# A change to a kernel

A Trainium2 kernel in Tile for eight cores. Each change is traced through the code before it is run; then its result is given, and at the end why.

## The inputs

From the reference program:

~~~python
kernel_name = 'mk_adaln_d2_jaxref_r8_ca90e5'
~~~

The reference program's inputs, by name, type and shape, before any split over the cores:

~~~text
L0_attn_hidden_states: bfloat16 [8, 256, 128]
L0_attn_Wq: bfloat16 [128, 128]
L0_attn_bq: bfloat16 [128]
L0_attn_Wv: bfloat16 [128, 128]
L0_attn_bv: bfloat16 [128]
L0_attn_anomaly_matrix: bfloat16 [128, 128]
L0_ffn_router_w: bfloat16 [128, 8]
L0_ffn_router_b: bfloat16 [8]
L0_ffn_sw1: bfloat16 [128, 256]
L0_ffn_sb1: bfloat16 [256]
L0_ffn_sw2: bfloat16 [256, 128]
L0_ffn_sb2: bfloat16 [128]
L0_ffn_rw1: bfloat16 [8, 128, 256]
L0_ffn_rb1: bfloat16 [8, 256]
L0_ffn_rw2: bfloat16 [8, 256, 128]
L0_ffn_rb2: bfloat16 [8, 128]
L0_c: bfloat16 [8, 128]
L0_wmod: bfloat16 [128, 768]
L1_attn_Wq: bfloat16 [128, 128]
L1_attn_bq: bfloat16 [128]
L1_attn_Wk: bfloat16 [128, 128]
L1_attn_bk: bfloat16 [128]
L1_attn_Wv: bfloat16 [128, 128]
L1_attn_bv: bfloat16 [128]
L1_attn_temperature: bfloat16 [16, 1, 1]
L1_ffn_gate_w: bfloat16 [8, 128]
L1_ffn_w_gate: bfloat16 [8, 128, 176]
L1_ffn_w_up: bfloat16 [8, 128, 176]
L1_ffn_w_down: bfloat16 [8, 176, 128]
L1_ffn_sw_gate: bfloat16 [128, 176]
L1_ffn_sw_up: bfloat16 [128, 176]
L1_ffn_sw_down: bfloat16 [176, 128]
L1_ffn_shared_gate_w: bfloat16 [1, 128]
L1_c: bfloat16 [8, 128]
L1_wmod: bfloat16 [128, 768]
~~~

## The kernel

This version passes the check below. Lines that stand in the diff are not repeated here, as marked.

~~~python
import numpy as np
import concourse.tile as tile
from concourse import mybir
F32 = mybir.dt.float32
F16 = mybir.dt.float16
BF16 = mybir.dt.bfloat16
AF = mybir.ActivationFunctionType
# ... lines 8 to 15 stand in the diff
        "L0_c": (CORES, None),
        "L1_c": (CORES, None),
    }
def kernel(tc: tile.TileContext, ins: dict, outs: list) -> None:
# ... lines 20 to 270 stand in the diff
            e = sb.tile([128, 2, 8], F32, name="e" + nm)
            V.scalar_tensor_tensor(e[:], d[:], 1.0, den[:], op0=ALU.add, op1=ALU.mult)
            em = sb.tile([128, 2, 8], F32, name="em" + nm)
            V.tensor_tensor(em[:], e[:], msk[:], op=ALU.mult)
            z = sb.tile([128, 2, 1], F32, name="z" + nm)
            V.tensor_reduce(out=z[:, :, 0], in_=em[:] if renorm else e[:], op=ALU.add, axis=AX.X)
# ... lines 277 to 299 stand in the diff
            for c in range(2):
# ... lines 301 to 402 stand in the diff
            cc.remote_dma_broadcast_einops(every[:], mine[:], remote_sem=recv, repeat="R p f -> S p R f")
            cc.wait_inc(recv, 16, acquire=[every[:]])
        SP.dma_start(out=out.rearrange("r (p j) d -> p r (j d)", j=2), in_=every[:])
~~~

## The check

Each version is built for the chip and then run in the instruction-level simulator with its race detector on. The run must end, and the outputs must be finite and agree with the reference within bounds. A version can fail by a data race, a semaphore race, a deadlock, NaN or inf, wrong values, a read of memory that it has not written, or a refusal by the build. The simulator fills memory that was never written with NaN and refuses most reads of bytes that still belong to an earlier tile. Tile gives a tile its slot at its first write; tiles of one tag take their slots in the order in which the code first writes them, while other ready work may be reordered; a deadlock over slots is found when the kernel is built.

## Change 1, to the kernel above

~~~diff
--- before.py
+++ after.py
@@ -8,8 +8,6 @@
 ALU = mybir.AluOpType
 AX = mybir.AxisListType
 CORES = ("core_a", "core_b", "hbm")
-NC_ = 8
-E0, E1 = 8, 8
 def input_shard_spec():
     return {
         "L0_attn_hidden_states": (CORES, None, None),
@@ -20,251 +18,241 @@
     nc = tc.nc
     V, S, T, G, SP = nc.vector, nc.scalar, nc.tensor, nc.gpsimd, nc.sync
     out = outs[0]
-    cst = np.zeros((128, 132), np.float32)
+    cst = np.zeros((128, 260), np.float32)
     cst[:, :128] = np.eye(128)
     for j in range(4):
         cst[:, 128 + j] = ((np.arange(128) % 32) // 8 == j).astype(np.float32)
+    cst[:16, 132:260] = (np.arange(128)[None, :] // 8 == np.arange(16)[:, None]).astype(np.float32)
     cst_d = nc.inline_tensor(cst, name="cst")
     with tc.sbuf_pool(name="sb", bufs=1) as sb, tc.sbuf_pool(name="wk", bufs=3) as wk, tc.psum_pool(
         name="ps", bufs=2
     ) as ps:
-        def bank(tag, shape, dt=F32, bufs=None):
-            t = ps.tile(shape, dt, tag=tag, name=tag) if bufs is None else ps.tile(shape, dt, tag=tag, name=tag, bufs=bufs)
-            return t
-        def A(shape, dt=F32, bufs=4):
-            return bank("a", shape, dt, bufs)
+        def A(shape, dt=F32):
+            return ps.tile(shape, dt, tag="a", name="a", bufs=5)
         def B(shape, dt=F32):
-            return bank("b", shape, dt, 2)
-        def C(shape, dt=F32):
-            return bank("c", shape, dt, 2)
-        x_sb = sb.tile([128, 2, 128], BF16, name="x_sb")
-        SP.dma_start(out=x_sb[:], in_=ins["L0_attn_hidden_states"][0].rearrange("(p j) d -> p j d", j=2))
-        ccol = sb.tile([128, 2], BF16, name="ccol")
-        S.dma_start(out=ccol[:, 0:1], in_=ins["L0_c"][:, :].rearrange("o p -> p o"))
-        S.dma_start(out=ccol[:, 1:2], in_=ins["L1_c"][:, :].rearrange("o p -> p o"))
-        cs = sb.tile([128, 132], F32, name="cs")
-        SP.dma_start(out=cs[:], in_=cst_d[:, :])
-        ident = cs[:, 0:128]
-        wmod = sb.tile([128, 2, 768], BF16, name="wmod")
-        SP.dma_start(out=wmod[:, 0, :], in_=ins["L0_wmod"][:, :])
+            return ps.tile(shape, dt, tag="b", name="b", bufs=3)
+        S.preload_act_table_set("natural_log_exp_and_others")
         def load(name, shape, src, eng=SP, dt=BF16):
             t = sb.tile(shape, dt, name=name)
             eng.dma_start(out=t[:], in_=src)
             return t
+        def col(ap):
+            return ap.rearrange("(p o) -> p o", o=1)
+        def row(ap):
+            return ap.rearrange("(o p) -> o p", o=1)
+        c0 = load("c0", [128, 1], ins["L0_c"][:, :].rearrange("o p -> p o"))
+        x_sb = load("x_sb", [128, 2, 128], ins["L0_attn_hidden_states"][0].rearrange("(p j) d -> p j d", j=2))
+        wm0 = load("wm0", [128, 768], ins["L0_wmod"][:, :])
+        cs = load("cs", [128, 260], cst_d[:, :], dt=F32)
+        ident = cs[:, 0:128]
+        am0 = load("am0", [128, 128], ins["L0_attn_anomaly_matrix"][:, :])
         wq0 = load("wq0", [128, 128], ins["L0_attn_Wq"][:, :])
-        am0 = load("am0", [128, 128], ins["L0_attn_anomaly_matrix"][:, :])
         wv0 = load("wv0", [128, 128], ins["L0_attn_Wv"][:, :])
-        bq0 = load("bq0", [128, 1], ins["L0_attn_bq"][:].rearrange("(p o) -> p o", o=1), S)
-        bv0 = load("bv0", [1, 128], ins["L0_attn_bv"][:].rearrange("(o p) -> o p", o=1), S)
-        rows = sb.tile([27, 128], BF16, name="rows")
-        G.dma_start(out=rows[0:8, :], in_=ins["L1_ffn_gate_w"][:, :])
-        G.dma_start(out=rows[8:9, :], in_=ins["L1_ffn_shared_gate_w"][:, :])
-        G.dma_start(out=rows[9:25, :], in_=ins["L0_ffn_rb1"][:, :].rearrange("e (c h) -> (e c) h", c=2))
-        G.dma_start(out=rows[25:27, :], in_=ins["L0_ffn_sb1"][:].rearrange("(c h) -> c h", c=2))
-        rwr = load("rwr", [128, 8], ins["L0_ffn_router_w"][:, :], S)
-        rbr = load("rbr", [1, 8], ins["L0_ffn_router_b"][:].rearrange("(o p) -> o p", o=1), S)
-        b2 = sb.tile([9, 128], BF16, name="b2")
-        G.dma_start(out=b2[0:8, :], in_=ins["L0_ffn_rb2"][:, :])
-        G.dma_start(out=b2[8:9, :], in_=ins["L0_ffn_sb2"][:].rearrange("(o p) -> o p", o=1))
         w1 = sb.tile([128, 9, 256], BF16, name="w1")
         w2 = sb.tile([128, 9, 2, 128], BF16, name="w2")
         SP.dma_start(out=w1[:, 8, :], in_=ins["L0_ffn_sw1"][:, :])
+        SP.dma_start(out=w1[:, 0:8, :], in_=ins["L0_ffn_rw1"][:, :, :].rearrange("e d h -> d e h"))
         SP.dma_start(out=w2[:, 8, :, :], in_=ins["L0_ffn_sw2"][:, :].rearrange("(c p) d -> p c d", c=2))
-        SP.dma_start(out=w1[:, 0:8, :], in_=ins["L0_ffn_rw1"][:, :, :].rearrange("e d h -> d e h"))
         SP.dma_start(out=w2[:, 0:8, :, :], in_=ins["L0_ffn_rw2"][:, :, :].rearrange("e (c p) d -> p e c d", c=2))
-        SP.dma_start(out=wmod[:, 1, :], in_=ins["L1_wmod"][:, :])
+        wm1 = load("wm1", [128, 768], ins["L1_wmod"][:, :])
         wqkv = sb.tile([128, 384], BF16, name="wqkv")
-        brow = sb.tile([1, 384], BF16, name="brow")
         for i, n in enumerate(("k", "v", "q")):
             SP.dma_start(out=wqkv[:, i * 128 : (i + 1) * 128], in_=ins["L1_attn_W" + n][:, :])
-            SP.dma_start(out=brow[:, i * 128 : (i + 1) * 128], in_=ins["L1_attn_b" + n][:].rearrange("(o p) -> o p", o=1))
-        tcol = sb.tile([128, 1], BF16, name="tcol")
-        for d in range(8):
-            G.dma_start(out=tcol[d::8, :], in_=ins["L1_attn_temperature"][:, 0, :])
         wg = sb.tile([128, 9, 176], BF16, name="wg")
         wu = sb.tile([128, 9, 176], BF16, name="wu")
         wd = sb.tile([88, 9, 2, 128], BF16, name="wd")
         SP.dma_start(out=wg[:, 0:8, :], in_=ins["L1_ffn_w_gate"][:, :, :].rearrange("e d h -> d e h"))
+        SP.dma_start(out=wg[:, 8, :], in_=ins["L1_ffn_sw_gate"][:, :])
         SP.dma_start(out=wu[:, 0:8, :], in_=ins["L1_ffn_w_up"][:, :, :].rearrange("e d h -> d e h"))
+        SP.dma_start(out=wu[:, 8, :], in_=ins["L1_ffn_sw_up"][:, :])
         SP.dma_start(out=wd[:, 0:8, :, :], in_=ins["L1_ffn_w_down"][:, :, :].rearrange("e (c p) d -> p e c d", c=2))
-        SP.dma_start(out=wg[:, 8, :], in_=ins["L1_ffn_sw_gate"][:, :])
-        SP.dma_start(out=wu[:, 8, :], in_=ins["L1_ffn_sw_up"][:, :])
         SP.dma_start(out=wd[:, 8, :, :], in_=ins["L1_ffn_sw_down"][:, :].rearrange("(c p) d -> p c d", c=2))
-        S.preload_act_table_set("natural_log_exp_and_others")
+        bq0 = load("bq0", [128, 1], col(ins["L0_attn_bq"][:]), G)
+        bv0 = load("bv0", [1, 128], row(ins["L0_attn_bv"][:]), G)
+        rwr = load("rwr", [128, 8], ins["L0_ffn_router_w"][:, :], G)
+        rbr = load("rbr", [1, 8], row(ins["L0_ffn_router_b"][:]), G)
+        rows = sb.tile([27, 128], BF16, name="rows")
+        G.dma_start(out=rows[9:25, :], in_=ins["L0_ffn_rb1"][:, :].rearrange("e (c h) -> (e c) h", c=2))
+        G.dma_start(out=rows[25:27, :], in_=ins["L0_ffn_sb1"][:].rearrange("(c h) -> c h", c=2))
+        G.dma_start(out=rows[0:8, :], in_=ins["L1_ffn_gate_w"][:, :])
+        G.dma_start(out=rows[8:9, :], in_=ins["L1_ffn_shared_gate_w"][:, :])
+        b2 = sb.tile([9, 128], BF16, name="b2")
+        G.dma_start(out=b2[0:8, :], in_=ins["L0_ffn_rb2"][:, :])
+        G.dma_start(out=b2[8:9, :], in_=row(ins["L0_ffn_sb2"][:]))
+        c1 = load("c1", [128, 1], ins["L1_c"][:, :].rearrange("o p -> p o"), G)
+        temp = load("temp", [16, 1], ins["L1_attn_temperature"][:, 0, :], G)
+        brow = sb.tile([1, 384], BF16, name="brow")
+        for i, n in enumerate(("k", "v", "q")):
+            G.dma_start(out=brow[:, i * 128 : (i + 1) * 128], in_=row(ins["L1_attn_b" + n][:]))
         eps = sb.tile([128, 2], F32, name="eps")
         V.memset(eps[:, 0:1], 1e-5)
         V.memset(eps[:, 1:2], 1e-18)
-        ones16 = sb.tile([1, 256], F16, name="ones16")
-        V.memset(ones16[:], 1.0)
-        ones32 = sb.tile([1, 128], F32, name="ones32")
+        onesb = sb.tile([128, 256], BF16, name="onesb")
+        V.memset(onesb[:], 1.0)
+        o01 = sb.tile([128, 2, 2], F32, name="o01")
+        V.memset(o01[:, :, 0], 0.0)
+        V.memset(o01[:, :, 1], 1.0)
+        ones32 = sb.tile([128, 128], F32, name="ones32")
         V.memset(ones32[:], 1.0)
-        identb = sb.tile([128, 128], BF16, name="identb")
-        V.tensor_copy(identb[:], ident)
-        identh = sb.tile([128, 128], F16, name="identh")
-        V.tensor_copy(identh[:], ident)
-        sil = sb.tile([128, 2], F32, name="sil")
-        ex = sb.tile([128, 2], F32, name="ex")
-        S.activation(ex[:], ccol[:], AF.Exp, scale=-1.0)
-        V.tensor_scalar(ex[:], ex[:], 1.0, None, op0=ALU.add)
-        V.reciprocal(ex[:], ex[:])
-        V.tensor_tensor(sil[:], ex[:], ccol[:], op=ALU.mult)
-        shl = sb.tile([128, 2, 2], BF16, name="shl")
-        V.tensor_copy(shl[:, :, 0], sil[:])
-        V.tensor_tensor(shl[:, :, 1], sil[:], shl[:, :, 0], op=ALU.subtract)
-        sbc = sb.tile([128, 4, 128], BF16, name="sbc")
-        V.tensor_copy(sbc[:], shl[:].rearrange("p a b -> p (a b)").unsqueeze(2).to_broadcast([128, 4, 128]))
-        mb0 = A([128, 512])
-        for lo, hi, src in ((0, 384, 0), (384, 512, 640)):
-            for t in range(2):
-                T.matmul(mb0[:, lo:hi], sbc[:, t, :], wmod[:, 0, src : src + hi - lo], start=t == 0, stop=t == 1)
-        mod0 = sb.tile([128, 512], F32, name="mod0")
-        S.copy(mod0[:, 0:128], mb0[:, 0:128])
-        V.tensor_scalar(mod0[:, 128:256], mb0[:, 128:256], 1.0, None, op0=ALU.add)
-        mb1 = A([128, 256])
-        for lo, src in ((0, 256), (128, 640)):
-            for t in range(2):
-                T.matmul(mb1[:, lo : lo + 128], sbc[:, 2 + t, :], wmod[:, 1, src : src + 128], start=t == 0, stop=t == 1)
-        mc = C([128, 6])
-        for i, (l, k) in enumerate(((0, 3), (0, 4), (1, 0), (1, 1), (1, 3), (1, 4))):
-            for t in range(2):
-                T.matmul(mc[:, i : i + 1], wmod[:, l, k * 128 : (k + 1) * 128], shl[:, l, t : t + 1], start=t == 0, stop=t == 1)
-        mcol = sb.tile([128, 6], F32, name="mcol")
-        V.tensor_copy(mcol[:], mc[:])
-        for i in (1, 3, 5):
-            V.tensor_scalar(mcol[:, i : i + 1], mcol[:, i : i + 1], 1.0, None, op0=ALU.add)
-        gg = sb.tile([128, 2, 2, 128], F32, name="gg")
-        def clamp_gate(dst, src, n):
-            g = wk.tile([128, 256], F32, name="cg_g")
-            S.copy(g[:], src)
-            a = wk.tile([128, 256], F32, name="cg_a")
-            V.scalar_tensor_tensor(a[:], g[:], -1.0, g[:], op0=ALU.mult, op1=ALU.max)
-            V.tensor_scalar(a[:], a[:], 0.25, None, op0=ALU.max)
-            s = wk.tile([128, 256], F32, name="cg_s")
-            V.tensor_scalar(s[:], g[:], 0.0, 2.0, op0=ALU.is_ge, op1=ALU.mult)
-            V.scalar_tensor_tensor(dst, s[:], -1.0, a[:], op0=ALU.add, op1=ALU.mult)
-        clamp_gate(gg[:, 0, :, :].rearrange("p a b -> p (a b)"), mb0[:, 256:512], 0)
-        clamp_gate(gg[:, 1, :, :].rearrange("p a b -> p (a b)"), mb1[:], 1)
+        def warm(n, rhs, lhsT):
+            w = B([128, 256])
+            for _ in range(n):
+                T.matmul(w[:], lhsT, rhs, start=True, stop=True)
+        warm(14, onesb[:], onesb[:, 0:128])
+        def silu_bc(c, nm):
+            e = sb.tile([128, 1], F32, name="sl" + nm)
+            S.activation(e[:], c[:], AF.Exp, scale=-1.0)
+            V.tensor_scalar(e[:], e[:], 1.0, None, op0=ALU.add)
+            V.reciprocal(e[:], e[:])
+            V.tensor_tensor(e[:], e[:], c[:], op=ALU.mult)
+            hl = sb.tile([128, 2, 128], BF16, name="hl" + nm)
+            V.tensor_scalar(hl[:, 0, :], ones32[:], e[:, 0:1], None, op0=ALU.mult)
+            V.scalar_tensor_tensor(hl[:, 1, :], ones32[:], e[:, 0:1], hl[:, 0, :], op0=ALU.mult, op1=ALU.subtract)
+            return hl
+        def mod_cols(wm, hl, nm):
+            mc = B([128, 2, 2])
+            for i, k in enumerate((0, 1, 3, 4)):
+                for t in range(2):
+                    T.matmul(mc[:, i // 2, i % 2 : i % 2 + 1], wm[:, k * 128 : (k + 1) * 128], hl[:, t, 0:1], start=t == 0, stop=t == 1)
+            m = sb.tile([128, 2, 2], F32, name="mc" + nm)
+            V.tensor_tensor(m[:], mc[:], o01[:], op=ALU.add)
+            return m
+        def gates(wm, hl, nm):
+            mb = B([128, 2, 128])
+            for i, k in enumerate((2, 5)):
+                for t in range(2):
+                    T.matmul(mb[:, i, :], hl[:, t, :], wm[:, k * 128 : (k + 1) * 128], start=t == 0, stop=t == 1)
+            t = sb.tile([128, 2, 128], F32, name="gt" + nm)
+            V.tensor_scalar(t[:], mb[:], 0.0, 0.5, op0=ALU.is_ge, op1=ALU.subtract)
+            b = sb.tile([128, 2, 128], F32, name="gb" + nm)
+            V.scalar_tensor_tensor(b[:], mb[:], 4.0, t[:], op0=ALU.mult, op1=ALU.mult)
+            g = sb.tile([128, 2, 128], F32, name="gg" + nm)
+            V.scalar_tensor_tensor(g[:], b[:], 0.5, t[:], op0=ALU.max, op1=ALU.mult)
+            return g
+        def ln_T(x, nm):
+            st = wk.tile([128, 2, 6], F32, name="ln_st")
+            mv = sb.tile([128, 2, 2], F32, name="mv" + nm)
+            rs = sb.tile([128, 2], F32, name="rs" + nm)
+            for j in range(2):
+                V.bn_stats(st[:, j, :], x[:, j, :])
+            for j in range(2):
+                V.bn_aggr(mv[:, j, :], st[:, j, :])
+            S.activation(rs[:], mv[:, :, 1], AF.Ln, bias=eps[:, 0:1])
+            S.activation(rs[:], rs[:], AF.Exp, scale=-0.5)
+            xn = sb.tile([128, 2, 128], F32, name="xn" + nm)
+            tp = B([128, 256])
+            for j in range(2):
+                V.tensor_scalar(xn[:, j, :], x[:, j, :], mv[:, j, 0:1], rs[:, j : j + 1], op0=ALU.subtract, op1=ALU.mult)
+                T.transpose(tp[:, j * 128 : (j + 1) * 128], xn[:, j, :], ident)
+            return tp
+        hl0 = silu_bc(c0, "0")
+        tp = ln_T(x_sb, "a")
+        mc0 = mod_cols(wm0, hl0, "0")
+        isq = float(1.0 / np.sqrt(128.0))
         bps = B([128, 128])
         T.matmul(bps[:], am0[:], wq0[:], start=True, stop=True)
+        hT = sb.tile([128, 256], F32, name="hT")
+        V.tensor_scalar(hT[:], tp[:], mc0[:, 0, 1:2], mc0[:, 0, 0:1], op0=ALU.mult, op1=ALU.add)
+        sq = sb.tile([128, 256], F32, name="sq")
+        S.activation(sq[:], tp[:], AF.Square, scale=mc0[:, 0, 1:2], bias=mc0[:, 0, 0:1])
         bhl = sb.tile([128, 2, 128], BF16, name="bhl")
-        V.tensor_copy(bhl[:, 0, :], bps[:])
+        S.copy(bhl[:, 0, :], bps[:])
         V.tensor_tensor(bhl[:, 1, :], bps[:], bhl[:, 0, :], op=ALU.subtract)
-        gps = B([128, 129])
+        ssb = B([128, 256])
+        T.matmul(ssb[:], ones32[:], sq[:], start=True, stop=True)
+        gps = A([128, 129])
         for t in range(2):
             T.matmul(gps[:, 0:128], wq0[:], bhl[:, t, :], start=t == 0, stop=t == 1)
         for t in range(2):
             T.matmul(gps[:, 128:129], bhl[:, t, :], bq0[:], start=t == 0, stop=t == 1)
+        nb = sb.tile([128, 256], F32, name="nb")
+        S.activation(nb[:], ssb[:], AF.Ln, bias=eps[:, 1:2])
+        S.activation(nb[:], nb[:], AF.Exp, scale=0.5)
         gsb = sb.tile([128, 129], F32, name="gsb")
-        S.copy(gsb[:], gps[:])
-        wvp = C([128, 128], BF16)
+        S.mul(gsb[:], gps[:], isq)
+        rb = sb.tile([128, 256], F32, name="rb")
+        V.tensor_scalar(rb[:], nb[:], 1e-9, None, op0=ALU.add)
+        V.reciprocal(rb[:], rb[:])
+        sT = sb.tile([128, 256], F32, name="sT")
+        V.tensor_tensor(sT[:], hT[:], rb[:], op=ALU.mult)
+        sT16 = sb.tile([128, 256], F16, name="sT16")
+        G.tensor_copy(sT16[:], sT[:])
+        ssc = B([128, 2])
+        for j in range(2):
+            T.matmul(ssc[:, j : j + 1], sq[:, j * 128 : (j + 1) * 128], ones32[:, 0:1], start=True, stop=True)
+        nrm = sb.tile([128, 2], F32, name="nrm")
+        S.activation(nrm[:], ssc[:], AF.Ln, bias=eps[:, 1:2])
+        S.activation(nrm[:], nrm[:], AF.Exp, scale=0.5)
+        identb = sb.tile([128, 128], BF16, name="identb")
+        G.tensor_copy(identb[:], ident)
+        identh = sb.tile([128, 128], F16, name="identh")
+        G.tensor_copy(identh[:], ident)
+        yps = A([128, 256])
+        T.matmul(yps[:], gsb[:, 0:128], sT[:], start=True, stop=True)
+        yT = sb.tile([128, 256], F32, name="yT")
+        S.activation(yT[:], yps[:], AF.Identity, bias=gsb[:, 128:129])
+        wvp = B([128, 128], BF16)
         T.transpose(wvp[:], wv0[:], identb[:])
         wvT = sb.tile([128, 128], BF16, name="wvT")
         V.tensor_copy(wvT[:], wvp[:])
-        def ln_stats(x, nm):
-            st = wk.tile([128, 2, 6], F32, name="ln_st")
-            mv = sb.tile([128, 2, 2], F32, name="mv" + nm)
-            rs = sb.tile([128, 2], F32, name="rs" + nm)
-            for j in range(2):
-                V.bn_stats(st[:, j, :], x[:, j, :])
-                V.bn_aggr(mv[:, j, :], st[:, j, :])
-            S.activation(rs[:], mv[:, :, 1], AF.Ln, bias=eps[:, 0:1])
-            S.activation(rs[:], rs[:], AF.Exp, scale=-0.5)
-            return mv, rs
-        def norm_T(x, nm, sbi):
-            mv, rs = ln_stats(x, nm)
-            xn = sb.tile([128, 2, 128], F32, name="xn" + nm)
-            tp = B([128, 256])
-            for j in range(2):
-                V.tensor_scalar(xn[:, j, :], x[:, j, :], mv[:, j, 0:1], rs[:, j : j + 1], op0=ALU.subtract, op1=ALU.mult)
-                T.transpose(tp[:, j * 128 : (j + 1) * 128], xn[:, j, :], ident)
-            h16 = sb.tile([128, 256], F16, name="h16" + nm)
-            h32 = sb.tile([128, 256], F32, name="h32" + nm)
-            S.activation(h32[:], tp[:], AF.Identity, bias=mcol[:, sbi : sbi + 1], scale=mcol[:, sbi + 1 : sbi + 2])
-            V.tensor_copy(h16[:], h32[:])
-            return h16, h32
-        mv, rs = ln_stats(x_sb, "a")
-        h = sb.tile([128, 2, 128], F32, name="h")
-        ss = sb.tile([128, 2], F32, name="ss")
-        for j in range(2):
-            t1 = wk.tile([128, 128], F32, name="t1")
-            V.scalar_tensor_tensor(t1[:], x_sb[:, j, :], mv[:, j, 0:1], mod0[:, 128:256], op0=ALU.subtract, op1=ALU.mult)
-            V.scalar_tensor_tensor(h[:, j, :], t1[:], rs[:, j : j + 1], mod0[:, 0:128], op0=ALU.mult, op1=ALU.add)
-            sq = wk.tile([128, 128], F32, name="sq")
-            S.activation(sq[:], h[:, j, :], AF.Square, accum_out=ss[:, j : j + 1])
-        nrm = sb.tile([128, 2], F32, name="nrm")
-        S.activation(nrm[:], ss[:], AF.Ln, bias=eps[:, 1:2])
-        S.activation(nrm[:], nrm[:], AF.Exp, scale=0.5)
-        rn = sb.tile([128, 2], F32, name="rn")
-        V.tensor_scalar(rn[:], nrm[:], 1e-9, None, op0=ALU.add)
-        V.reciprocal(rn[:], rn[:])
-        stp = B([128, 256])
-        for j in range(2):
-            V.tensor_scalar(h[:, j, :], h[:, j, :], rn[:, j : j + 1], None, op0=ALU.mult)
-            T.transpose(stp[:, j * 128 : (j + 1) * 128], h[:, j, :], ident)
-        sT = sb.tile([128, 256], F32, name="sT")
-        S.copy(sT[:], stp[:])
-        sT16 = sb.tile([128, 256], F16, name="sT16")
-        V.tensor_copy(sT16[:], stp[:])
-        yps = B([128, 256])
-        T.matmul(yps[:], gsb[:, 0:128], sT[:], start=True, stop=True)
-        yT = sb.tile([128, 256], F32, name="yT")
-        S.activation(yT[:], yps[:], AF.Identity, bias=gsb[:, 128:129])
-        vps = A([128, 2, 128])
+        gg0 = gates(wm0, hl0, "0")
+        P0 = sb.tile([128, 2, 256], F16, name="P0")
+        z0 = sb.tile([128, 2], F32, name="z0")
+        m0 = sb.tile([128, 2], F32, name="m0")
+        ptp = A([128, 2, 256], F16)
+        PT = sb.tile([128, 2, 256], F16, name="PT")
+        scp = A([128, 2, 256])
+        for i in range(2):
+            T.matmul(scp[:, i, :], yT[:, i * 128 : (i + 1) * 128], sT[:], start=True, stop=True)
+        vps = B([128, 2, 128])
         v0 = sb.tile([128, 2, 128], F16, name="v0")
         for j in range(2):
             T.matmul(vps[:, j, :], sT16[:, j * 128 : (j + 1) * 128], wvT[:], start=True, stop=False)
-            T.matmul(vps[:, j, :], ones16[:, 0:128], bv0[:], start=False, stop=True)
-            V.tensor_tensor(v0[:, j, :], vps[:, j, :], gg[:, 0, 0, :], op=ALU.mult)
-        isq = float(1.0 / np.sqrt(128.0))
-        P0 = sb.tile([128, 2, 256], F16, name="P0")
-        z0 = sb.tile([128, 2], F32, name="z0")
-        m0 = sb.tile([128, 2], F32, name="m0")
-        ptp = C([128, 2, 256], F16)
-        PT = sb.tile([128, 2, 256], F16, name="PT")
+            T.matmul(vps[:, j, :], onesb[0:1, 0:128], bv0[:], start=False, stop=True)
         for i in range(2):
-            scp = A([128, 256])
-            T.matmul(scp[:], yT[:, i * 128 : (i + 1) * 128], sT[:], start=True, stop=True)
-            V.tensor_reduce(out=m0[:, i : i + 1], in_=scp[:], op=ALU.max, axis=AX.X)
-            V.tensor_scalar(m0[:, i : i + 1], m0[:, i : i + 1], -isq, None, op0=ALU.mult)
-            S.activation(P0[:, i, :], scp[:], AF.Exp, bias=m0[:, i : i + 1], scale=isq, accum_out=z0[:, i : i + 1])
+            V.tensor_reduce(out=m0[:, i : i + 1], in_=scp[:, i, :], op=ALU.max, axis=AX.X, negate=True)
+            S.activation(P0[:, i, :], scp[:, i, :], AF.Exp, bias=m0[:, i : i + 1], accum_out=z0[:, i : i + 1])
             for k in range(2):
                 T.transpose(ptp[:, k, i * 128 : (i + 1) * 128], P0[:, i, k * 128 : (k + 1) * 128], identh[:])
+        V.tensor_tensor(v0[:], vps[:], gg0[:, 0:1, :].to_broadcast([128, 2, 128]), op=ALU.mult)
+        for i in range(2):
             V.tensor_copy(PT[:, :, i * 128 : (i + 1) * 128], ptp[:, :, i * 128 : (i + 1) * 128])
         rz = sb.tile([128, 2], F32, name="rz")
         V.reciprocal(rz[:], z0[:])
         V.tensor_tensor(rz[:], rz[:], nrm[:], op=ALU.mult)
         x1 = sb.tile([128, 2, 128], F32, name="x1")
+        cps = B([128, 2, 128])
         for i in range(2):
-            cps = B([128, 128])
             for k in range(2):
-                T.matmul(cps[:], PT[:, k, i * 128 : (i + 1) * 128], v0[:, k, :], start=k == 0, stop=k == 1)
-            V.scalar_tensor_tensor(x1[:, i, :], cps[:], rz[:, i : i + 1], x_sb[:, i, :], op0=ALU.mult, op1=ALU.add)
-        rtp = C([128, 27], BF16)
-        T.transpose(rtp[:], rows[:], identb[0:27, 0:27])
+                T.matmul(cps[:, i, :], PT[:, k, i * 128 : (i + 1) * 128], v0[:, k, :], start=k == 0, stop=k == 1)
+            V.scalar_tensor_tensor(x1[:, i, :], cps[:, i, :], rz[:, i : i + 1], x_sb[:, i, :], op0=ALU.mult, op1=ALU.add)
+        rtp = B([128, 28], BF16)
+        T.transpose(rtp[:, 0:27], rows[:], identb[0:27, 0:27])
         rcol = sb.tile([128, 27], F32, name="rcol")
-        V.tensor_copy(rcol[:], rtp[:])
-        rwf = sb.tile([128, 8], F32, name="rwf")
-        V.tensor_copy(rwf[:], rwr[:])
-        rbf = sb.tile([1, 8], F32, name="rbf")
-        V.tensor_copy(rbf[:], rbr[:])
+        V.tensor_copy(rcol[:], rtp[:, 0:27])
+        rcolb = sb.tile([128, 9], BF16, name="rcolb")
+        G.tensor_copy(rcolb[:], rcol[:, 0:9])
         w2g = sb.tile([128, 18, 128], F16, name="w2g")
         b2g = sb.tile([9, 128], F32, name="b2g")
-        wdg = sb.tile([88, 18, 128], F16, name="wdg")
-        G.tensor_tensor(w2g[:], w2[:].rearrange("p e c d -> p (e c) d"), gg[:, 0, 1:2, :].to_broadcast([128, 18, 128]), op=ALU.mult)
-        G.tensor_tensor(b2g[:], b2[:], gg[0:9, 0, 1, :], op=ALU.mult)
-        G.tensor_tensor(wdg[:], wd[:].rearrange("p e c d -> p (e c) d"), gg[0:88, 1, 1:2, :].to_broadcast([88, 18, 128]), op=ALU.mult)
-        def route(lg, nm, renorm):
-            l = sb.tile([128, 2, 9], F32, name="l" + nm)
-            V.tensor_copy(l[:], lg)
+        for lo, hi in ((16, 18), (0, 8), (8, 16)):
+            G.tensor_tensor(
+                w2g[:, lo:hi, :],
+                w2[:].rearrange("p e c d -> p (e c) d")[:, lo:hi, :],
+                gg0[:, 1:2, :].to_broadcast([128, hi - lo, 128]),
+                op=ALU.mult,
+            )
+            if lo == 16:
+                G.tensor_tensor(b2g[:], b2[:], gg0[0:9, 1, :], op=ALU.mult)
+        def route(l, nm, renorm):
+            mx = sb.tile([128, 2, 8], F32, name="mx" + nm)
+            for j in range(2):
+                V.max(out=mx[:, j, :], in_=l[:, j, 0:8])
             l8 = l[:, :, 0:8]
-            mx = sb.tile([128, 2, 8], F32, name="mx" + nm)
-            for j in range(2):
-                V.max(out=mx[:, j, :], in_=l[:, j, 0:8])
             d = sb.tile([128, 2, 8], F32, name="d" + nm)
             V.tensor_tensor(d[:], l8, mx[:, :, 0:1].to_broadcast([128, 2, 8]), op=ALU.subtract)
+            S.activation(d[:], d[:], AF.Tanh, scale=0.5)
             msk = sb.tile([128, 2, 8], F32, name="k" + nm)
             V.tensor_tensor(msk[:], l8, mx[:, :, 1:2].to_broadcast([128, 2, 8]), op=ALU.is_ge)
-            S.activation(d[:], d[:], AF.Tanh, scale=0.5)
             den = sb.tile([128, 2, 8], F32, name="n" + nm)
             V.tensor_scalar(den[:], d[:], -1.0, 1.0, op0=ALU.mult, op1=ALU.add)
             V.reciprocal(den[:], den[:])
@@ -277,23 +265,25 @@
             V.reciprocal(z[:], z[:])
             w = sb.tile([128, 2, 9], F32, name="w" + nm)
             V.tensor_tensor(w[:, :, 0:8], em[:], z[:].to_broadcast([128, 2, 8]), op=ALU.mult)
-            return l, w
-        h16, h32 = norm_T(x1, "b", 0)
-        lg = C([128, 2, 9])
-        for j in range(2):
-            T.matmul(lg[:, j, 0:8], h32[:, j * 128 : (j + 1) * 128], rwf[:], start=True, stop=False)
-            T.matmul(lg[:, j, 0:8], ones32[:], rbf[:], start=False, stop=True)
-        l0 = sb.tile([128, 2, 9], F32, name="l0x")
-        V.memset(l0[:], 1.0)
-        V.tensor_copy(l0[:, :, 0:8], lg[:, :, 0:8])
-        _, wr0 = route(l0[:], "r0", False)
-        V.memset(wr0[:, :, 8], 1.0)
-        wtp = C([9, 256])
-        for j in range(2):
-            T.transpose(wtp[:, j * 128 : (j + 1) * 128], wr0[:, j, :], ident)
-        wT = sb.tile([9, 256], F32, name="wT")
-        V.tensor_copy(wT[:], wtp[:])
+            return w
+        def mod_T(tp, m, nm):
+            h16 = sb.tile([128, 256], F16, name="h16" + nm)
+            for j in range(2):
+                sl = slice(j * 128, (j + 1) * 128)
+                V.tensor_scalar(h16[:, sl], tp[:, sl], m[:, 1:2], m[:, 0:1], op0=ALU.mult, op1=ALU.add)
+            return h16
+        def mod_lo(tp, m, h16, nm):
+            h32 = sb.tile([128, 256], F32, name="h32" + nm)
+            S.activation(h32[:], tp[:], AF.Identity, scale=m[:, 1:2], bias=m[:, 0:1])
+            lo = sb.tile([128, 256], F16, name="hlo" + nm)
+            V.tensor_tensor(lo[:], h32[:], h16[:], op=ALU.subtract)
+            return lo
+        tp = ln_T(x1, "b")
+        S.preload_act_table_set("gelu_and_others")
+        h16 = mod_T(tp, mc0[:, 1, :], "b")
+        hlo = mod_lo(tp, mc0[:, 1, :], h16, "b")
         x2 = sb.tile([128, 2, 128], F32, name="x2")
+        wr0 = None
         for n, e in enumerate([8, 0, 1, 2, 3, 4, 5, 6, 7]):
             up = A([128, 2, 256])
             a1 = wk.tile([128, 2, 256], F16, name="a1")
@@ -301,102 +291,190 @@
                 T.matmul(up[:, c, :], w1[:, e, c * 128 : (c + 1) * 128], h16[:], start=True, stop=True)
                 bi = 9 + 2 * e + c
                 S.activation(a1[:, c, :], up[:, c, :], AF.Gelu, bias=rcol[:, bi : bi + 1])
+            if n == 0:
+                lg = B([128, 2, 8])
+                for j in range(2):
+                    T.matmul(lg[:, j, :], h16[:, j * 128 : (j + 1) * 128], rwr[:], start=True, stop=False)
+                    T.matmul(lg[:, j, :], hlo[:, j * 128 : (j + 1) * 128], rwr[:], start=False, stop=False)
+                    T.matmul(lg[:, j, :], onesb[0:1, 0:128], rbr[:], start=False, stop=True)
+                lr0 = sb.tile([128, 2, 8], F32, name="lr0")
+                V.tensor_copy(lr0[:], lg[:])
+                wr0 = route(lr0, "r0", False)
+                V.memset(wr0[:, :, 8], 1.0)
+                wtp = B([9, 256])
+                for j in range(2):
+                    T.transpose(wtp[:, j * 128 : (j + 1) * 128], wr0[:, j, :], ident)
+                wT = sb.tile([9, 256], F32, name="wT")
+                V.tensor_copy(wT[:], wtp[:])
             dn = B([128, 2, 128])
             for j in range(2):
                 for c in range(2):
-                    T.matmul(dn[:, j, :], a1[:, c, j * 128 : (j + 1) * 128], w2g[:, 2 * e + c, :], start=c == 0, stop=c == 1 and e != 8)
-                if e == 8:
-                    T.matmul(dn[:, j, :], wT[:, j * 128 : (j + 1) * 128], b2g[:], start=False, stop=True)
+                    T.matmul(dn[:, j, :], a1[:, c, j * 128 : (j + 1) * 128], w2g[:, 2 * e + c, :], start=c == 0, stop=c == 1)
             for j in range(2):
                 if e == 8:
                     V.tensor_tensor(x2[:, j, :], dn[:, j, :], x1[:, j, :], op=ALU.add)
                 else:
                     V.scalar_tensor_tensor(x2[:, j, :], dn[:, j, :], wr0[:, j, e : e + 1], x2[:, j, :], op0=ALU.mult, op1=ALU.add)
-        h16, _ = norm_T(x2, "c", 2)
+            if n == 1:
+                bz = B([128, 2, 128])
+                for j in range(2):
+                    T.matmul(bz[:, j, :], wT[:, j * 128 : (j + 1) * 128], b2g[:], start=True, stop=True)
+                V.tensor_tensor(x2[:], bz[:], x2[:], op=ALU.add)
+        hl1 = silu_bc(c1, "1")
+        mc1 = mod_cols(wm1, hl1, "1")
+        gg1 = gates(wm1, hl1, "1")
+        wdg = sb.tile([88, 18, 128], F16, name="wdg")
+        G.tensor_tensor(wdg[:], wd[:].rearrange("p e c d -> p (e c) d"), gg1[0:88, 1:2, :].to_broadcast([88, 18, 128]), op=ALU.mult)
+        sel16 = sb.tile([16, 128], BF16, name="sel16")
+        G.tensor_copy(sel16[:], cs[0:16, 132:260])
+        tps = B([128, 1])
+        T.matmul(tps[:], sel16[:], temp[:], start=True, stop=True)
+        tcol = sb.tile([128, 1], F32, name="tcol")
+        V.tensor_copy(tcol[:], tps[:])
         tmk = sb.tile([128, 4], F32, name="tmk")
         V.tensor_tensor(tmk[:], cs[:, 128:132], tcol[:].to_broadcast([128, 4]), op=ALU.mult)
+        dga = sb.tile([128, 128], F32, name="dga")
+        G.tensor_tensor(dga[:], ident, gg1[:, 0, :], op=ALU.mult)
+        sel2 = sb.tile([2, 2, 256], BF16, name="sel2")
+        G.tensor_copy(sel2[:], cs[0:2, 0:2].unsqueeze(2).to_broadcast([2, 2, 256]))
+        sel9 = sb.tile([9, 9, 128], F16, name="sel9")
+        G.tensor_copy(sel9[:], cs[0:9, 0:9].unsqueeze(2).to_broadcast([9, 9, 128]))
+        tp = ln_T(x2, "c")
+        h16 = mod_T(tp, mc1[:, 0, :], "c")
         v1 = sb.tile([128, 2, 128], F16, name="v1")
+        k16 = sb.tile([128, 2, 128], F16, name="k16")
         km = sb.tile([128, 4, 2, 128], F16, name="km")
         for j in range(2):
-            kv = A([128, 256])
+            kv = B([128, 256])
             T.matmul(kv[:], h16[:, j * 128 : (j + 1) * 128], wqkv[:, 0:256], start=True, stop=False)
-            T.matmul(kv[:], ones16[:, 0:128], brow[:, 0:256], start=False, stop=True)
+            T.matmul(kv[:], onesb[0:1, 0:128], brow[:, 0:256], start=False, stop=True)
+            V.tensor_copy(k16[:, j, :], kv[:, 0:128])
             S.copy(v1[:, j, :], kv[:, 128:256])
-            for m in range(4):
-                V.tensor_scalar(km[:, m, j, :], kv[:, 0:128], tmk[:, m : m + 1], None, op0=ALU.mult)
-        qp = A([128, 256])
+        qp = B([128, 256])
         T.matmul(qp[:], wqkv[:, 256:384], h16[:], start=True, stop=False)
-        T.matmul(qp[:], brow[:, 256:384], ones16[:], start=False, stop=True)
+        T.matmul(qp[:], brow[:, 256:384], onesb[0:1, :], start=False, stop=True)
+        for m in range(4):
+            V.tensor_scalar(km[:, m, :, :], k16[:], tmk[:, m : m + 1], None, op0=ALU.mult)
         qT = sb.tile([128, 2, 128], F32, name="qT")
         S.copy(qT[:].rearrange("p a b -> p (a b)"), qp[:])
-        qz = sb.tile([128, 16, 2, 128], BF16, name="qz")
-        G.memset(qz[:], 0.0)
-        ops = C([128, 2, 128])
+        opsT = B([128, 2, 128])
+        qs = sb.tile([128, 2, 128], BF16, name="qs")
         hs = [4 * g + m for m in range(4) for g in range(4)]
         for n, hd in enumerate(hs):
             g, m = hd // 4, hd % 4
+            r = slice(32 * g, 32 * g + 32)
+            hc = slice(8 * hd, 8 * hd + 8)
+            wide = n in (1, 4, 6, 9, 11, 14)
             ap = A([128, 2, 256])
-            for p1 in range(2):
+            def scores(more):
+                for p1 in range(2):
+                    T.matmul(
+                        ap[:, p1, :],
+                        km[r, m, p1, :],
+                        v1[r, :, :].rearrange("p a b -> p (a b)"),
+                        start=p1 == 0 or not more,
+                        stop=not more,
+                    )
+            scores(False)
+            nm = wk.tile([128, 2], BF16, name="nm")
+            V.tensor_reduce(out=nm[:], in_=ap[:], op=ALU.max, axis=AX.X, negate=True)
+            pe = wk.tile([128, 2, 256], BF16, name="pe")
+            z = wk.tile([128, 2], F32, name="zz")
+            if wide:
+                mt = B([2, 128], BF16)
+                T.transpose(mt[:], nm[:], identb[:])
+                mts = wk.tile([2, 128], BF16, name="mts")
+                V.tensor_copy(mts[:], mt[:])
+                scores(True)
                 T.matmul(
-                    ap[:, p1, :],
-                    km[32 * g : 32 * g + 32, m, p1, :],
-                    v1[32 * g : 32 * g + 32, :, :].rearrange("p a b -> p (a b)"),
-                    start=True,
+                    ap[:].rearrange("p b c -> p (b c)"),
+                    mts[:],
+                    sel2[:].rearrange("p b c -> p (b c)"),
+                    start=False,
                     stop=True,
                 )
-            nm = wk.tile([128, 2], F32, name="nm")
-            V.tensor_reduce(out=nm[:], in_=ap[:], op=ALU.max, axis=AX.X, negate=True)
-            pe = wk.tile([128, 2, 256], BF16, name="pe")
-            z = wk.tile([128, 2, 1], F32, name="zz")
-            for p1 in range(2):
-                S.activation(pe[:, p1, :], ap[:, p1, :], AF.Exp, bias=nm[:, p1 : p1 + 1], accum_out=z[:, p1, :])
+                S.activation(pe[:], ap[:], AF.Exp)
+                zt = wk.tile([128, 2, 128], BF16, name="zt")
+                G.tensor_tensor(zt[:], pe[:, :, 0:128], pe[:, :, 128:256], op=ALU.add)
+                zu = wk.tile([128, 2, 64], F32, name="zu")
+                G.tensor_tensor(zu[:], zt[:, :, 0:64], zt[:, :, 64:128], op=ALU.add)
+                V.tensor_reduce(out=z[:], in_=zu[:], op=ALU.add, axis=AX.X)
+            else:
+                for u in range(2):
+                    S.activation(pe[:, u, :], ap[:, u, :], AF.Exp, bias=nm[:, u : u + 1], accum_out=z[:, u : u + 1])
             V.reciprocal(z[:], z[:])
+            G.tensor_tensor(qs[:, :, hc], qT[:, :, hc], z[:].unsqueeze(2).to_broadcast([128, 2, 8]), op=ALU.mult)
+            for j in range(2):
+                for p1 in range(2):
+                    T.matmul(opsT[:, j, hc], pe[:, p1, j * 128 : (j + 1) * 128], qs[:, p1, hc], start=p1 == 0, stop=p1 == 1)
+        oT = sb.tile([128, 2, 128], F32, name="oT")
+        x3p = B([128, 2, 128])
+        x3 = sb.tile([128, 2, 128], F32, name="x3")
+        for j in range(2):
+            (V.tensor_copy if j else S.copy)(oT[:, j, :], opsT[:, j, :])
+            T.matmul(x3p[:, j, :], oT[:, j, :], dga[:], start=True, stop=True)
+            V.tensor_tensor(x3[:, j, :], x3p[:, j, :], x2[:, j, :], op=ALU.add)
+        tp = ln_T(x3, "d")
+        S.preload_act_table_set("silu_and_others")
+        h16 = mod_T(tp, mc1[:, 1, :], "d")
+        hlo = mod_lo(tp, mc1[:, 1, :], h16, "d")
+        sl = sb.tile([88, 9, 2, 256], F16, name="sl")
+        for n in range(9):
+            gp = A([128, 2, 256])
+            for c in range(2):
+                T.matmul(gp[0:88, c, :], wg[:, n, c * 88 : (c + 1) * 88], h16[:], start=True, stop=True)
+            S.activation(sl[:, n, :, :], gp[0:88, :, :], AF.Silu)
+            if n == 0:
+                lg1 = B([128, 2, 9])
+                for j in range(2):
+                    T.matmul(lg1[:, j, :], h16[:, j * 128 : (j + 1) * 128], rcolb[:], start=True, stop=False)
+                    T.matmul(lg1[:, j, :], hlo[:, j * 128 : (j + 1) * 128], rcolb[:], start=False, stop=True)
+                lr1 = sb.tile([128, 2, 9], F32, name="lr1")
+                V.tensor_copy(lr1[:], lg1[:])
+                wr1 = route(lr1, "r1", True)
+                sg = sb.tile([128, 2], F32, name="sg")
+                S.activation(sg[:], lr1[:, :, 8], AF.Tanh, scale=0.5)
+                V.tensor_scalar(wr1[:, :, 8], sg[:], 0.5, 0.5, op0=ALU.mult, op1=ALU.add)
+        wtp = B([9, 256])
+        for j in range(2):
+            T.transpose(wtp[:, j * 128 : (j + 1) * 128], wr1[:, j, :], ident)
+        wT1 = sb.tile([9, 256], F16, name="wT1")
+        V.tensor_copy(wT1[:], wtp[:])
+        hw = sb.tile([128, 9, 256], F16, name="hw")
+        for n in range(5):
+            es = [e for e in (2 * n, 2 * n + 1) if e < 9]
+            wb = A([128, 2, 256])
+            for i, e in enumerate(es):
+                T.matmul(wb[:, i, :], sel9[:, e, :], wT1[:], start=True, stop=True)
             V.tensor_tensor(
-                qz[:, hd, :, 8 * hd : 8 * hd + 8],
-                qT[:, :, 8 * hd : 8 * hd + 8],
-                z[:].to_broadcast([128, 2, 8]),
+                hw[:, es[0] : es[-1] + 1, :],
+                wb[:, 0 : len(es), :],
+                h16[:].unsqueeze(1).to_broadcast([128, len(es), 256]),
                 op=ALU.mult,
             )
-            for p1 in range(2):
-                T.matmul(
-                    ops[:].rearrange("p a b -> p (a b)"),
-                    qz[:, hd, p1, :],
-                    pe[:, p1, :],
-                    start=n == 0 and p1 == 0,
-                    stop=n == 15 and p1 == 1,
-                )
-        x3 = sb.tile([128, 2, 128], F32, name="x3")
-        for j in range(2):
-            V.tensor_tensor(x3[:, j, :], ops[:, j, :], gg[:, 1, 0, :], op=ALU.mult)
-            V.tensor_tensor(x3[:, j, :], x3[:, j, :], x2[:, j, :], op=ALU.add)
-        h16, h32 = norm_T(x3, "d", 4)
-        lg1 = C([128, 2, 9])
-        for j in range(2):
-            T.matmul(lg1[:, j, :], h32[:, j * 128 : (j + 1) * 128], rcol[:, 0:9], start=True, stop=True)
-        l1, wr1 = route(lg1[:], "r1", True)
-        sg = sb.tile([128, 2], F32, name="sg")
-        S.activation(sg[:], l1[:, :, 8], AF.Tanh, scale=0.5)
-        V.tensor_scalar(wr1[:, :, 8], sg[:], 0.5, 0.5, op0=ALU.mult, op1=ALU.add)
-        acc = x3
-        for n, e in enumerate(range(9)):
-            gp = A([88, 2, 256])
-            up = A([88, 2, 256])
+        dn = B([128, 2, 128])
+        for e in range(9):
+            up = A([128, 2, 256])
             for c in range(2):
-                T.matmul(gp[:, c, :], wg[:, e, c * 88 : (c + 1) * 88], h16[:], start=True, stop=True)
-            for c in range(2):
-                T.matmul(up[:, c, :], wu[:, e, c * 88 : (c + 1) * 88], h16[:], start=True, stop=True)
-            sl = wk.tile([88, 2, 256], F16, name="sl")
-            S.activation(sl[:], gp[:], AF.Silu)
+                T.matmul(up[0:88, c, :], wu[:, e, c * 88 : (c + 1) * 88], hw[:, e, :], start=True, stop=True)
             ml = wk.tile([88, 2, 256], F16, name="ml")
-            V.tensor_tensor(ml[:], up[:], sl[:], op=ALU.mult)
-            dn = B([128, 2, 128])
+            if e % 2 == 1:
+                us = wk.tile([88, 2, 256], F16, name="us")
+                S.copy(us[:], up[0:88])
+                V.tensor_tensor(ml[:], us[:], sl[:, e, :, :], op=ALU.mult)
+            else:
+                V.tensor_tensor(ml[:], up[0:88], sl[:, e, :, :], op=ALU.mult)
             for j in range(2):
                 for c in range(2):
-                    T.matmul(dn[:, j, :], ml[:, c, j * 128 : (j + 1) * 128], wdg[:, 2 * e + c, :], start=c == 0, stop=c == 1)
-            for j in range(2):
-                V.scalar_tensor_tensor(acc[:, j, :], dn[:, j, :], wr1[:, j, e : e + 1], acc[:, j, :], op0=ALU.mult, op1=ALU.add)
+                    T.matmul(
+                        dn[:, j, :],
+                        ml[:, c, j * 128 : (j + 1) * 128],
+                        wdg[:, 2 * e + c, :],
+                        start=e == 0 and c == 0 and j == 0,
+                        stop=e == 8 and c == 1 and j == 1,
+                    )
         mine = sb.tile([128, 256], BF16, name="mine")
-        V.tensor_copy(mine[:], acc[:].rearrange("p a b -> p (a b)"))
+        V.tensor_tensor(mine[:], dn[:].rearrange("p a b -> p (a b)"), x3[:].rearrange("p a b -> p (a b)"), op=ALU.add)
         every = sb.tile([128, 8, 256], BF16, name="every")
         with tc.collective(replica_groups=[list(range(8))], shared_outs=[every[:]], sems=1) as cc:
             (recv,) = cc.sems
~~~

### Trace

1. Hunks in order.
 - Three unused constants go.
 - `cst` grows to 260 columns. The PSUM tags become "a" (5 buffers) and "b" (3 buffers). Loads move between queues. `warm`, `silu_bc`, `mod_cols`, `gates` and `ln_T` replace the old modulation code, and layer-0 attention works in a transposed layout.
 - `route` takes an SBUF tile. `mod_T` and `mod_lo` split h into fp16 high and low parts.
 - Layer-0 FFN takes its router inside trip 0 and its bias in trip 1.
 - Layer-1 attention gains a `wide` branch, `opsT` and `dga`.
 - The last FFN scales h by routing weights in `hw` and sums all experts in one bank, `dn`.

2. PSUM space. Tags "a" and "b" ask for 5 + 3 = 8 slots of one bank, which is all eight banks. The largest tile, `[128, 2, 256]` F32, is 2048 bytes, exactly one bank. It fits.

3. Can tag "b" lock up? The first writes begin w, tp, mc, bps, ssb, ssc, wvp, mb, vps, cps. `bps` needs w's slot, which is free after the warm matmuls. `ssb` needs a slot from mc or tp: mc's only reader writes `mc0`, and tp's readers `hT` and `sq` need only `mc0`, already written. In layer 1, `opsT` is first written at n=0, a narrow trip; `mt` first appears at n=1 and rotates through the other two slots. At the end `dn` is the last "b" tile. Tag "a" holds `ptp` and `scp` together with three slots spare. No cycle appears.

4. Modulation values. `mod_cols` puts chunks 0, 1, 3, 4 at `[i // 2, i % 2]`, and `o01` adds 1 to the scale entries only. For the gate, t is ±0.5, b = 4·g·t = 2|g|, and max(b, 0.5)·t is ±max(|g|, 0.25), which equals the old clamp. Each V instruction here reads at most one PSUM tensor.

5. Layer-0 attention. `ssb` sums squares over partitions and broadcasts; `ssc` gives the same sums by token. `gsb` carries `isq`, column 128 included, so `yT` is already scaled. The Exp then needs no scale and takes `m0` from the negated max. The `ptp` transposes are even F16 runs, and `rtp` has 28 columns, so the pair padding after element 26 stays inside the tile.

6. First writers. `rcolb` is written from `rcol`; `temp` is 16 rows, and `sel16` repeats each over 8 partitions, as the old `tcol[d::8, :]` did. `wr0` is `None` only until trip 0 assigns it, and the update of x2 in trip 0 (e=8) does not read it. `wT` is read in trip 1, after its copy in trip 0. Every name has its writer.

7. Layer-0 FFN bias. The old shared-expert group added `wT` times `b2g`; now `bz` adds the same product to x2 after trip 1. The additions sit on V and depend through `x2`. `wr0[:, :, 8]` is still 1, so the shared bias is kept.

8. Attention orientation. The old `ops[t, j, d]` summed `qz` columns against `pe`. Now `opsT[:, j, hc]` has `pe` stationary and `qs` moving, so its partitions are d and its columns t. `T.matmul(x3p[:, j, :], oT[:, j, :], dga[:], ...)` turns that back and multiplies by the gate, because `dga` is the identity times the gate row. Head 0 writes columns 0–7 for each j and head 15 columns 120–127; all 128 are filled.

9. Do the start flags in `opsT` damage earlier heads? A start clears the bank's bits, not its data. Each (j, hc) group starts at p1=0 and ends at p1=1 before the next starts, so a closed group's sum survives.

10. The wide branch, n=1 (hd=4, g=1, m=0). `scores(False)` fills both halves; the reduce gives the negated max. Then `scores(True)` has a start at p1=0, which clears the bits of the whole bank; p1=1 without a start overwrites 256 clear columns, and the `mts` matmul adds to 512 set columns. With `sel2[k, b, c]` = 1 at k=b the addend is `nm[s, b]`. The sum is right, and 512 fp32 columns is the limit for one matmul.

11. Row tiles in that bank. For n=1, 6, 9, 11, 14 g is 1, 2, 1, 3, 2, so the score matmuls use rows 32g while `mts`, with K=2, uses row tile 0. The Trainium skill's PSUM page says different row tiles may not write one bank at the same time, and TensorE queue order alone does not prevent it. Is there separation? The `mts` matmul waits for `V.tensor_copy(mts[:], mt[:])`, which waits for the transpose; the two 256-column score matmuls are written after the transpose and need only the reduce that reads `ap` to have finished. While V makes a PSUM copy of about 250 ns, the scores stream for about 215 ns on a warm array. The copy usually covers them, but no line orders their completion. This stays open as a real hazard that the printed timing tends to avoid; whether the check models concurrent row tiles cannot be read from the code.

12. `nm` is BF16: a max reduce selects a value and sums nothing, so low-precision accumulation is not in play. The same rounded `nm` shifts both numerator and `z`, so rounding cancels. As an ACTIVATE bias in the narrow branch it is a 2-byte pointer operand; the Trainium skill allows per-partition pointers there and does not say which dtypes. That leaves a small build doubt.

13. The wide `z`. G adds SBUF halves of 128, then of 64 into fp32, and V reduces 64. G touches no PSUM. `zt` in BF16 costs about 0.4% per term, mostly averaged out.

14. Last FFN. `wb` broadcasts row e of `wT1`; for n=4, `es` is [8] and only half 0 is read. Since up is linear in h, scaling h by w equals scaling the expert. `dn` has one start, at e=0, j=0, c=0; at j=1, c=0 the bits are clear, so it overwrites and c=1 adds. Trip 4 adds to all of it, and e=8 closes it. The two halves use disjoint columns of the same partitions, the idiom that the PSUM page names as working. `mine` then adds x3 once.

15. Forecast. Layouts, slots and accumulation flags close. The riskiest access is the `mts` matmul into `ap` after the scores; its sum is closed by `start=p1 == 0 or not more`, while its row-tile separation rests on the copy of `mts` taking longer than two short matmuls. A PSUM conflict is the first alternative and a refusal over the BF16 bias the second. Neither is certain, so a pass is the likelier outcome.

Verdict before the run: it passes the check (chance of passing: 66 in 100).

### Result

The version failed with a data race.

~~~text
concourse.bass_interp.WorkerRaceCondition: Worker process crashed during simulation: 1 (exit code 1), 2 (exit code 1), 3 (exit code 1), 4 (exit code 1), 5 (exit code 1), 6 (exit code 1), 7 (exit code 1), 8 (exit code 1)
Worker 1 raised bass_rust.PsumBankConflict: PSUM bank conflict (core 0): PE WRITE(a_707) and the earlier PE WRITE(a_707) both use PSUM bank 6, partitions 0-31, and nothing orders them: the earlier instruction is PE instruction #342 and engine PE is only synchronized with PE instructions through #338. PSUM collision: two Tensor Engine matmuls from different row tiles (stationary operands at SBUF partitions 64 and 0, tiling mode 32x128) write the same PSUM bank quadrant (partitions 0-127 and 0-127) without ordering. The PE array runs different row tiles of one tiling mode concurrently; on trn2 t [cut]
Prior Instruction I-719 :  PE Matmult out=[dt.float32@a_707_set+256:[[512, 128], [1, 256]]] in=[dt.float16@v1_571_set+16384:[[256, 32], [1, 256]], dt.float16@km_573_set+65920:[[1024, 32], [1, 128]]] start_tensor_calc=False stop_tensor_calc=False tile_size=(32, 128) tile_position=(64, 0) ldweights=False  layer=timed_kernel
Current Instruction I-720 :  PE Matmult out=[dt.float32@a_707_set:[[512, 128], [1, 512]]] in=[dt.bfloat16@sel2_549_set:[[512, 2], [1, 512]], dt.bfloat16@mts_716_set:[[128, 2], [1, 128]]] start_tensor_calc=False stop_tensor_calc=True tile_size=(32, 128) tile_position=(0, 0) ldweights=False  update:S[PE_88]++1 layer=timed_kernel
Prior Instruction Traceback:
File "kernel.py", line 388, in kernel
scores(True)
File "kernel.py", line 371, in scores
T.matmul(
~~~

## Trying a fix

Step 11 found it: I-719 is `scores(True)` at p1=1 for hd=9 (row tile 64), I-720 the `mts` matmul (row tile 0), both in `a_707`; PE was synchronized only through #338, not #342. Adding `nm` through `identb` over all 128 rows removes the second row tile.

~~~diff
--- before.py
+++ after.py
@@ -336,6 +336,4 @@
         dga = sb.tile([128, 128], F32, name="dga")
         G.tensor_tensor(dga[:], ident, gg1[:, 0, :], op=ALU.mult)
-        sel2 = sb.tile([2, 2, 256], BF16, name="sel2")
-        G.tensor_copy(sel2[:], cs[0:2, 0:2].unsqueeze(2).to_broadcast([2, 2, 256]))
         sel9 = sb.tile([9, 9, 128], F16, name="sel9")
         G.tensor_copy(sel9[:], cs[0:9, 0:9].unsqueeze(2).to_broadcast([9, 9, 128]))
@@ -382,16 +380,13 @@
             z = wk.tile([128, 2], F32, name="zz")
             if wide:
-                mt = B([2, 128], BF16)
-                T.transpose(mt[:], nm[:], identb[:])
-                mts = wk.tile([2, 128], BF16, name="mts")
-                V.tensor_copy(mts[:], mt[:])
                 scores(True)
-                T.matmul(
-                    ap[:].rearrange("p b c -> p (b c)"),
-                    mts[:],
-                    sel2[:].rearrange("p b c -> p (b c)"),
-                    start=False,
-                    stop=True,
-                )
+                for u in range(2):
+                    T.matmul(
+                        ap[:, u, :],
+                        identb[:],
+                        nm[:, u : u + 1].to_broadcast([128, 256]),
+                        start=False,
+                        stop=u == 1,
+                    )
                 S.activation(pe[:], ap[:], AF.Exp)
                 zt = wk.tile([128, 2, 128], BF16, name="zt")
~~~

Identity times the broadcast `nm` column adds the same BF16 value to each half, on set bits. A 128-row matmul is not another row tile of the 32-row mode; `kv` and `vps` already mix K=128 with K=1 in one bank. The "b" tag loses a user. New risks are the step-0 moving operand and the stop flags. The last FFN and collective, not yet reached, may hide a second fault. A pass is likelier. Chance of passing: 76 in 100.

The patched version passed the check.

The run confirms that no unordered pair of row tiles is left in the path it took, and that the rest of the kernel, the last FFN included, agrees with the reference; the patched version was not run on a chip. It cures the fault: one of the two 32-row tiles is gone. It gives up the transposed maxima and the single 512-column addition. No second place needs mending.

## Why change 1 failed

The deciding rule is on the Trainium skill's PSUM page and in the message: different row tiles of one tiling mode must not write one bank quadrant at once, and software must order them.

A chip is exposed too: that page reports error 1004 for such writes at four or more fp32 columns, and these overlap on 256. How often they coincide in this kernel was not run.

The first kernel never wrote one head's score tile from a second row tile.

The trace in hindsight. Step 11 found the pair, the rule and the missing order, and listed n=6 with g=2. It then discounted them: "The copy usually covers them". That set an estimate of 250 ns against 215 ns in place of an ordering, although the same step says "no line orders their completion".

It also left open "whether the check models concurrent row tiles". The check's description says that the race detector is on and that a data race fails a version. With the rule that step 11 cites, that was reason enough to forecast a failure. Step 15 repeated the discount; its "Neither is certain" treated an unordered pair as a matter of luck.

Step 12's build doubt over the BF16 `nm` bias was empty: this version built and ran, and the patched version keeps the bias. Why n=1, also with unequal row tiles, was not the pair reported is not settled by the message.

To carry over. When two matmuls write one PSUM bank on the same 32-partition quadrant, whether or not they accumulate there, compare their tiling modes and the start partitions of their stationary operands: different row tiles of one tiling mode need a completion wait or an explicit drain between them or must be brought out of that conflict, for example by one shared row tile, by a matmul over all rows or, where the two results need not add up in PSUM, by separate banks. A timing estimate is no such wait.
